# A change to a kernel

A Trainium2 kernel in raw Bass. Each change is traced through the code before it is run; then its result is given, and at the end why.

## The inputs

The reference program's inputs, by name, type and shape:

~~~text
x: float32 [32, 32, 256]
itok_B_0_7: int32 [32]
fside_8xS_0: float32 [8, 32]
itok_B_0_3: int32 [32]
itok_B_1_198: int32 [32]
L0_cond_weights: float32 [8, 32, 32]
L1_cond_weights: float32 [8, 32, 32]
L2_cond_W_base: float32 [256, 256]
L2_cond_Wt: float32 [256, 256]
L2_cond_A: float32 [4, 16, 256]
L2_cond_B_w: float32 [4, 256, 16]
L2_cond_Wp: float32 [256, 256]
L2_cond_scaling: float32 [4]
L3_cond_weights: float32 [200, 32, 32]
~~~

## The kernel

This version passes the check below.

~~~python
import concourse.bass as bass
from concourse import mybir
from contextlib import ExitStack
B, C, T = 32, 32, 256
SUBJECTS, CONDITIONS = 8, 200
EXPERTS, RANK = 4, 16
P = 128
J = P // C
G = B // J
KC = T // P
ER = EXPERTS * RANK
R4 = P // B
C8 = C // R4
SROWS = SUBJECTS * R4
QW = C + R4
SW = 2 * C8 * C + C
def cond_resid(nc, idx_col, idx_row, subj, const, ab, wtp, x, wb, w3, out):
    fp32, i32 = mybir.dt.float32, mybir.dt.int32
    ALU = mybir.AluOpType
    with ExitStack() as ctx:
        def sb(name, shape, dt=fp32):
            return ctx.enter_context(nc.sbuf_tensor(name, shape, dt))
        def sem(name):
            return ctx.enter_context(nc.semaphore(name))
        cond_col = sb("cond_col", [P, 2], i32)
        cond_rows = sb("cond_rows", [P, 1], i32)
        rows_sb = sb("rows_sb", [P, 2 * B], i32)
        subj_sb = sb("subj_sb", [SROWS + R4, SW + P])
        const_sb = sb("const_sb", [P, 3 + C + P])
        ab_sb = sb("ab_sb", [P, KC, 2, ER])
        wtp_sb = sb("wtp_sb", [P, 2, KC, T])
        x_sb = sb("x_sb", [P, G, T])
        m_sb = sb("m_sb", [P, KC, T])
        subject_of, expert_of, scale_of = (const_sb[:, i:i + 1] for i in range(3))
        eye_c = const_sb[:, 3:3 + C]
        eye_p = const_sb[:, 3 + C:3 + C + P]
        table = subj_sb[:, 0:SW]
        onehot = subj_sb[:, SW:SW + P]
        w3_rows = sb("w3_rows", [P, C8 * C])
        l3raw = sb("l3raw", [P, G, C])
        l3 = sb("l3", [P, G, C])
        l10 = sb("l10", [P, G, SW // C * R4])
        qt = sb("qt", [P, G, QW])
        bd = sb("bd", [P, G, P])
        ql3 = sb("ql3", [P, G, C])
        ones = sb("ones", [P, P])
        cb = sb("cb", [P, G, J, C])
        x2t = sb("x2t", [P, G, KC, P])
        gt = sb("gt", [P, KC, ER])
        h = sb("h", [ER, T])
        mask = sb("mask", [ER, B])
        z = sb("z", [ER, G * P])
        y = sb("y", [P, G, T])
        bank = [ctx.enter_context(nc.psum_tensor(f"bank{i}", [P, 512], fp32)) for i in range(8)]
        sel_ps = bank[0][:, 0:2 * C8 * C]
        selb_ps = bank[1][:, 0:C]
        qt_ps = bank[1][:, C:C + G * QW].rearrange("p (g c) -> p g c", g=G)
        gt_ps = bank[2][:, 0:KC * ER].rearrange("p (k n) -> p k n", k=KC)
        h_ps = bank[2][0:ER, T:2 * T]
        p_ps = bank[3][:, 0:G * C].rearrange("p (g d) -> p g d", g=G)
        c_ps = [bank[4 + j][:, 0:G * C] for j in range(J)]
        a_ps = [bank[0], bank[1], bank[2], bank[3]]
        z_ps = [bank[4], bank[5]]
        y_ps = [bank[6], bank[7], bank[0], bank[1], bank[2], bank[3]]
        cond_loaded, rows_loaded, subj_loaded, const_loaded = map(sem, ("cond_l", "rows_l", "subj_l", "const_l"))
        ab_loaded, wt_loaded, wp_loaded, wb_loaded, w3_loaded = map(sem, ("ab_l", "wt_l", "wp_l", "wb_l", "w3_l"))
        x_loaded = [sem(f"x_l{i}") for i in range(2)]
        stored = sem("stored")
        ones_done, bd_cleared, cond_rows_done = sem("ones_done"), sem("bd_cleared"), sem("cond_rows_done")
        onehot_done, sel_done, l10_done = sem("onehot_done"), sem("sel_done"), sem("l10_done")
        qt_mm, qt_done, l3raw_done, l3_done = sem("qt_mm"), sem("qt_done"), sem("l3raw_done"), sem("l3_done")
        p_mm, bd_act, bd_dve, ql3_done = sem("p_mm"), sem("bd_act"), sem("bd_dve"), sem("ql3_done")
        c_mm, c_done = sem("c_mm"), sem("c_done")
        gh_mm, gh_done, m_done, mask_done = sem("gh_mm"), sem("gh_done"), sem("m_done"), sem("mask_done")
        a_mm, x2t_done, z_mm, z_done = sem("a_mm"), sem("x2t_done"), sem("z_mm"), sem("z_done")
        y_mm, y_act, y_dve = sem("y_mm"), sem("y_act"), sem("y_dve")
        block = ctx.enter_context(nc.Block())
        HALF = G // 2
        @block.sync
        def _(sp):
            sp.dma_start(cond_col[:, :], idx_col).then_inc(cond_loaded, 16)
            sp.dma_start(rows_sb[:, :], idx_row.partition_broadcast(P)).then_inc(rows_loaded, 16)
            sp.dma_start(const_sb[:, :], const).then_inc(const_loaded, 16)
            sp.dma_start(wtp_sb[:, 0], wtp[:, 0]).then_inc(wt_loaded, 16)
            sp.dma_start(x_sb[:, 0:HALF], x[:, 0:HALF]).then_inc(x_loaded[0], 16)
            sp.dma_start(x_sb[:, HALF:G], x[:, HALF:G]).then_inc(x_loaded[1], 16)
            for n in range(G // 2):
                sp.wait_ge(y_act, n + 1)
                sp.wait_ge(y_dve, n + 1)
                sp.dma_start(out[:, 2 * n:2 * n + 2], y[:, 2 * n:2 * n + 2]).then_inc(stored, 16)
            sp.wait_ge(stored, 16 * (G // 2))
        @block.gpsimd
        def _(pool):
            nc.gpsimd.memset(ones[:, :], 1.0).then_inc(ones_done, 1)
            nc.gpsimd.memset(bd[:, :, :], 0.0).then_inc(bd_cleared, 1)
            pool.wait_ge(cond_loaded, 16)
            nc.gpsimd.tensor_scalar(cond_rows[:, :], cond_col[:, 0:1], float(R4), cond_col[:, 1:2],
                                    ALU.mult, ALU.add).then_inc(cond_rows_done, 1)
            pool.wait_ge(cond_rows_done, 1)
            pool.indirect_dma_start(w3_rows[:, :], None, w3,
                                    bass.IndirectOffsetOnAxis(ap=cond_rows[:, :], axis=0)).then_inc(w3_loaded, 16)
            pool.wait_ge(wb_loaded, 16)
            pool.wait_ge(const_loaded, 16)
            for k in range(KC):
                diag = m_sb[:, k, k * P:(k + 1) * P]
                nc.gpsimd.tensor_tensor(diag, diag, eye_p, ALU.add).then_inc(m_done, 1)
        @block.scalar
        def _(act):
            act.dma_start(subj_sb[:, :], subj).then_inc(subj_loaded, 16)
            act.dma_start(ab_sb[:, :, :, :], ab).then_inc(ab_loaded, 16)
            act.dma_start(wtp_sb[:, 1], wtp[:, 1]).then_inc(wp_loaded, 16)
            act.dma_start(m_sb[:, :, :], wb).then_inc(wb_loaded, 16)
            act.wait_ge(qt_mm, 1)
            nc.scalar.copy(qt[:, :, :], qt_ps).then_inc(qt_done, 1)
            act.wait_ge(gh_mm, 1)
            nc.scalar.copy(gt[:, :, :], gt_ps)
            nc.scalar.copy(h[:, :], h_ps).then_inc(gh_done, 1)
            act.wait_ge(p_mm, 1)
            act.wait_ge(bd_cleared, 1)
            for j in range(J // 2, J):
                q = slice(C * j, C * j + C)
                last = nc.scalar.copy(bd[q, :, q], p_ps[q])
            last.then_inc(bd_act, 1)
            for j in range(J):
                act.wait_ge(c_mm, j + 1)
                nc.scalar.copy(cb[:, :, j, :], c_ps[j].rearrange("p (g d) -> p g d", g=G)).then_inc(c_done, 1)
            for g in range(0, G, 2):
                act.wait_ge(y_mm, g + 1)
                nc.scalar.copy(y[:, g, :], y_ps[g % len(y_ps)][:, 0:T]).then_inc(y_act, 1)
        @block.vector
        def _(dve):
            dve.wait_ge(rows_loaded, 16)
            dve.wait_ge(subj_loaded, 16)
            dve.wait_ge(const_loaded, 16)
            pattern = onehot[0:SROWS, :].rearrange("p (b r) -> p b r", r=R4)
            nc.vector.scalar_tensor_tensor(
                out=pattern, in0=rows_sb[0:SROWS, 0:B].unsqueeze(2).broadcast_to([SROWS, B, R4]),
                scalar=subject_of[0:SROWS, :], in1=pattern, op0=ALU.is_equal, op1=ALU.mult).then_inc(onehot_done, 1)
            nc.vector.tensor_scalar(mask[:, :], rows_sb[0:ER, B:2 * B], expert_of[0:ER, :], scale_of[0:ER, :],
                                    ALU.is_equal, ALU.mult).then_inc(mask_done, 1)
            dve.wait_ge(sel_done, 1)
            blocks = l10[:, :, :].rearrange("p g (a b) -> p a g b", b=R4)
            nc.vector.transpose(blocks[:, 0:2 * C8], sel_ps.rearrange("p (a g b) -> p a g b", g=G, b=R4))
            nc.vector.transpose(blocks[:, 2 * C8:], selb_ps.rearrange("p (a g b) -> p a g b", g=G, b=R4)).then_inc(l10_done, 1)
            dve.wait_ge(w3_loaded, 16)
            nc.vector.transpose(l3raw[:, :, :].rearrange("p g (a b) -> p a g b", b=R4),
                                w3_rows[:, :].rearrange("p (a g b) -> p a g b", g=G, b=R4)).then_inc(l3raw_done, 1)
            dve.wait_ge(l3raw_done, 1)
            nc.vector.tensor_tensor(l3[:, :, :], l3raw[:, :, :], eye_c.unsqueeze(1).broadcast_to([P, G, C]),
                                    ALU.add).then_inc(l3_done, 1)
            dve.wait_ge(l3_done, 1)
            dve.wait_ge(qt_done, 1)
            nc.vector.tensor_tensor(ql3[:, :, :], l3[:, :, :], qt[:, :, C:C + 1].broadcast_to([P, G, C]),
                                    ALU.mult).then_inc(ql3_done, 1)
            dve.wait_ge(p_mm, 1)
            dve.wait_ge(bd_cleared, 1)
            for j in range(J // 2):
                q = slice(C * j, C * j + C)
                last = nc.vector.tensor_copy(bd[q, :, q], p_ps[q])
            last.then_inc(bd_dve, 1)
            dve.wait_ge(c_done, J)
            for n in range(G // 2):
                dve.wait_ge(a_mm, n + 1)
                pair = slice(2 * n, 2 * n + 2)
                bias = cb[:, pair].rearrange("p g j d -> p g (j d)").unsqueeze(2).broadcast_to([P, 2, KC, P])
                nc.vector.tensor_tensor(x2t[:, pair], a_ps[n][:, :].rearrange("p (g k n) -> p g k n", g=2, k=KC),
                                        bias, ALU.add).then_inc(x2t_done, 1)
            for n in range(2):
                dve.wait_ge(z_mm, n + 1)
                dve.wait_ge(mask_done, 1)
                half = slice(HALF * P * n, HALF * P * (n + 1))
                nc.vector.tensor_tensor(
                    z[:, half].rearrange("p (b d) -> p b d", d=C),
                    z_ps[n][0:ER, :].rearrange("p (b d) -> p b d", d=C),
                    mask[:, B // 2 * n:B // 2 * (n + 1)].unsqueeze(2).broadcast_to([ER, B // 2, C]),
                    ALU.mult).then_inc(z_done, 1)
            for g in range(1, G, 2):
                dve.wait_ge(y_mm, g + 1)
                nc.vector.tensor_copy(y[:, g, :], y_ps[g % len(y_ps)][:, 0:T]).then_inc(y_dve, 1)
        @block.tensor
        def _(pe):
            mm = nc.tensor.matmul
            pe.wait_ge(onehot_done, 1)
            mm(sel_ps, onehot, table[:, 0:2 * C8 * C], start=True, stop=True)
            mm(selb_ps, onehot, table[:, 2 * C8 * C:SW], start=True, stop=True).then_inc(sel_done, 1)
            pe.wait_ge(l10_done, 1)
            for g in range(G):
                for j in range(J):
                    q = slice(C * j, C * j + C)
                    last = mm(qt_ps[q, g, :], l10[q, g, 0:C], l10[q, g, C:C + QW],
                              start=True, stop=True, tile_position=(C * j, C * j))
            last.then_inc(qt_mm, 1)
            pe.wait_ge(ab_loaded, 16)
            pe.wait_ge(wt_loaded, 16)
            for k in range(KC):
                for c in range(KC):
                    mm(gt_ps[:, k, :], wtp_sb[:, 0, c, k * P:(k + 1) * P], ab_sb[:, c, 0, :],
                       start=(c == 0), stop=(c == KC - 1))
            pe.wait_ge(wp_loaded, 16)
            for c in range(KC):
                last = mm(h_ps, ab_sb[:, c, 1, :], wtp_sb[:, 1, c, :], start=(c == 0), stop=(c == KC - 1))
            last.then_inc(gh_mm, 1)
            pe.wait_ge(qt_done, 1)
            pe.wait_ge(l3_done, 1)
            for g in range(G):
                for j in range(J):
                    q = slice(C * j, C * j + C)
                    last = mm(p_ps[q, g, :], qt[q, g, 0:C], l3[q, g, :], start=True, stop=True,
                              tile_position=(C * j, C * j))
            last.then_inc(p_mm, 1)
            pe.wait_ge(ones_done, 1)
            pe.wait_ge(ql3_done, 1)
            for j in range(J):
                q = slice(C * j, C * j + C)
                mm(c_ps[j], ones[q, :], ql3[q, :, :], start=True, stop=True,
                   tile_position=(C * j, 0)).then_inc(c_mm, 1)
            pe.wait_ge(bd_act, 1)
            pe.wait_ge(bd_dve, 1)
            pe.wait_ge(gh_done, 1)
            for n in range(G // 2):
                if n % 2 == 0:
                    pe.wait_ge(x_loaded[n // 2], 16)
                for g in range(2 * n, 2 * n + 2):
                    for k in range(KC):
                        at = ((g % 2) * KC + k) * P
                        last = mm(a_ps[n][:, at:at + P], x_sb[:, g, k * P:(k + 1) * P], bd[:, g, :],
                                  start=True, stop=True)
                last.then_inc(a_mm, 1)
            pe.wait_ge(c_done, J)
            for n in range(2):
                pe.wait_ge(x2t_done, G // 4 * (n + 1))
                for k in range(KC):
                    last = mm(z_ps[n][0:ER, :], gt[:, k, :], x2t[:, HALF * n:HALF * (n + 1), k, :],
                              start=(k == 0), stop=(k == KC - 1))
                last.then_inc(z_mm, 1)
            pe.wait_ge(m_done, KC)
            for g in range(G):
                if g >= len(y_ps):
                    pe.wait_ge(y_dve if g % 2 else y_act, (g - len(y_ps)) // 2 + 1)
                acc = y_ps[g % len(y_ps)][:, 0:T]
                for k in range(KC):
                    mm(acc, x2t[:, g, k, :], m_sb[:, k, :], start=(k == 0), stop=False)
                if g % HALF == 0:
                    pe.wait_ge(z_done, g // HALF + 1)
                mm(acc, z[:, P * g:P * (g + 1)], h[:, :], start=False, stop=True).then_inc(y_mm, 1)
def kernel(**inputs):
    import numpy as _np
    import concourse.bacc as _bacc
    from concourse import mybir as _mybir
    from concourse.bass_utils import run_bass_kernel_spmd as _run
    a = {k: _np.asarray(v) for k, v in inputs.items()}
    f32 = a["x"].dtype
    w0 = a["L0_cond_weights"].reshape(SUBJECTS, C8, R4, C).transpose(0, 2, 1, 3).reshape(SROWS, C8 * C)
    w1 = a["L1_cond_weights"].reshape(SUBJECTS, C, C8, R4).transpose(0, 3, 2, 1).reshape(SROWS, C8 * C)
    bias = _np.repeat(a["fside_8xS_0"], R4, axis=0)
    eye = _np.eye(C, dtype=f32).reshape(C8, R4, C).transpose(1, 0, 2).reshape(R4, C8 * C)
    table = _np.concatenate([_np.concatenate([w1, w0, bias], 1),
                             _np.concatenate([eye, eye, _np.zeros((R4, C), f32)], 1)], 0)
    pattern = _np.tile(_np.eye(R4, dtype=f32), (SUBJECTS + 1, B))
    part = _np.arange(P)
    scale = _np.tile(_np.repeat(a["L2_cond_scaling"], RANK), P // ER)[:, None]
    const = _np.concatenate([(part // R4)[:, None].astype(f32), (part % ER // RANK)[:, None].astype(f32), scale,
                             _np.tile(_np.eye(C, dtype=f32), (J, 1)), _np.eye(P, dtype=f32)], 1)
    def by_partition(m):
        return m.reshape(KC, P, -1).transpose(1, 0, 2)
    def jg(idx):
        return idx.reshape(G, J).T.reshape(B)
    cond = jg(a["itok_B_1_198"])
    arrays = {
        "idx_col": _np.stack([_np.repeat(cond, R4), (part % R4).astype(cond.dtype)], 1),
        "idx_row": _np.concatenate([jg(a["itok_B_0_7"]), a["itok_B_0_3"]]),
        "subj": _np.concatenate([table, pattern], 1),
        "const": const,
        "ab": _np.stack([by_partition(a["L2_cond_A"].reshape(ER, T).T),
                         by_partition(a["L2_cond_B_w"].transpose(1, 0, 2).reshape(T, ER))], 2),
        "wtp": _np.stack([by_partition(a["L2_cond_Wt"]), by_partition(a["L2_cond_Wp"].T)], 1),
        "x": a["x"].reshape(G, J, C, T).transpose(1, 2, 0, 3).reshape(P, G, T),
        "wb": by_partition(a["L2_cond_W_base"].T),
        "w3": a["L3_cond_weights"].transpose(0, 2, 1).reshape(CONDITIONS, C8, R4, C)
              .transpose(0, 2, 1, 3).reshape(CONDITIONS * R4, C8 * C),
    }
    arrays = {f"in_{k}": _np.ascontiguousarray(v) for k, v in arrays.items()}
    nc = _bacc.Bacc("TRN2", target_bir_lowering=False, num_devices=1)
    args = [nc.dram_tensor(k, v.shape, _mybir.dt.from_np(v.dtype), kind="ExternalInput").ap()
            for k, v in arrays.items()]
    out = nc.dram_tensor("out_y", (P, G, T), _mybir.dt.from_np(f32), kind="ExternalOutput").ap()
    cond_resid(nc, *args, out)
    r = _run(nc, [arrays], core_ids=[0])
    y = r.results[0]["out_y"]
    return y.reshape(J, C, G, T).transpose(2, 0, 1, 3).reshape(B, C, T)
~~~

## The check

Each version is built for the chip and then run in the instruction-level simulator with its race detector on. The run must end, and the outputs must be finite and agree with the reference within bounds. A version can fail by a data race, a semaphore race, a deadlock, NaN or inf, wrong values, a read of memory that it has not written, or a refusal by the build. The simulator fills memory that was never written with NaN and refuses most reads of bytes that still belong to an earlier tile.

## Change 1, to the kernel above

~~~diff
--- before.py
+++ after.py
@@ -14,8 +14,11 @@
 SROWS = SUBJECTS * R4
 QW = C + R4
 SW = 2 * C8 * C + C
-def cond_resid(nc, idx_col, idx_row, subj, const, ab, wtp, x, wb, w3, out):
-    fp32, i32 = mybir.dt.float32, mybir.dt.int32
+HALF = G // 2
+CW = 2 + C + P + KC * 2 * ER
+WARM = (8, 2)
+def cond_resid(nc, idx_col, idx_row, subj, const, wtp, x, wb, w3, out):
+    fp32, fp32r, bf16, i32 = mybir.dt.float32, mybir.dt.float32r, mybir.dt.bfloat16, mybir.dt.int32
     ALU = mybir.AluOpType
     with ExitStack() as ctx:
         def sb(name, shape, dt=fp32):
@@ -25,17 +28,18 @@
         cond_col = sb("cond_col", [P, 2], i32)
         cond_rows = sb("cond_rows", [P, 1], i32)
         rows_sb = sb("rows_sb", [P, 2 * B], i32)
-        subj_sb = sb("subj_sb", [SROWS + R4, SW + P])
-        const_sb = sb("const_sb", [P, 3 + C + P])
-        ab_sb = sb("ab_sb", [P, KC, 2, ER])
+        subj_sb = sb("subj_sb", [SROWS + R4, SW + P + 1])
+        const_sb = sb("const_sb", [P, CW])
         wtp_sb = sb("wtp_sb", [P, 2, KC, T])
         x_sb = sb("x_sb", [P, G, T])
         m_sb = sb("m_sb", [P, KC, T])
-        subject_of, expert_of, scale_of = (const_sb[:, i:i + 1] for i in range(3))
-        eye_c = const_sb[:, 3:3 + C]
-        eye_p = const_sb[:, 3 + C:3 + C + P]
         table = subj_sb[:, 0:SW]
         onehot = subj_sb[:, SW:SW + P]
+        subject_of = subj_sb[:, SW + P:SW + P + 1]
+        expert_of, scale_of = const_sb[:, 0:1], const_sb[:, 1:2]
+        eye_c = const_sb[:, 2:2 + C]
+        eye_p = const_sb[:, 2 + C:2 + C + P]
+        ab_sb = const_sb[:, 2 + C + P:CW].rearrange("p (c w n) -> p c w n", c=KC, w=2)
         w3_rows = sb("w3_rows", [P, C8 * C])
         l3raw = sb("l3raw", [P, G, C])
         l3 = sb("l3", [P, G, C])
@@ -43,47 +47,60 @@
         qt = sb("qt", [P, G, QW])
         bd = sb("bd", [P, G, P])
         ql3 = sb("ql3", [P, G, C])
+        ql3_hi = sb("ql3_hi", [P, G, C], fp32r)
+        ql3_lo = sb("ql3_lo", [P, G, C], fp32r)
         ones = sb("ones", [P, P])
+        ones_r = sb("ones_r", [P, P], fp32r)
         cb = sb("cb", [P, G, J, C])
         x2t = sb("x2t", [P, G, KC, P])
+        x2t_hi = sb("x2t_hi", [P, G, KC, P], fp32r)
+        x2t_lo = sb("x2t_lo", [P, G, KC, P], fp32r)
+        m_hi = sb("m_hi", [P, KC, T], fp32r)
+        m_lo = sb("m_lo", [P, KC, T], fp32r)
         gt = sb("gt", [P, KC, ER])
-        h = sb("h", [ER, T])
-        mask = sb("mask", [ER, B])
-        z = sb("z", [ER, G * P])
+        h = sb("h", [P, T])
+        mask = sb("mask", [P, B // 2])
+        z = sb("z", [P, HALF * P])
         y = sb("y", [P, G, T])
+        warm = sb("warm", [P, 512], bf16)
         bank = [ctx.enter_context(nc.psum_tensor(f"bank{i}", [P, 512], fp32)) for i in range(8)]
         sel_ps = bank[0][:, 0:2 * C8 * C]
         selb_ps = bank[1][:, 0:C]
-        qt_ps = bank[1][:, C:C + G * QW].rearrange("p (g c) -> p g c", g=G)
-        gt_ps = bank[2][:, 0:KC * ER].rearrange("p (k n) -> p k n", k=KC)
-        h_ps = bank[2][0:ER, T:2 * T]
-        p_ps = bank[3][:, 0:G * C].rearrange("p (g d) -> p g d", g=G)
-        c_ps = [bank[4 + j][:, 0:G * C] for j in range(J)]
-        a_ps = [bank[0], bank[1], bank[2], bank[3]]
-        z_ps = [bank[4], bank[5]]
-        y_ps = [bank[6], bank[7], bank[0], bank[1], bank[2], bank[3]]
+        qt_ps = [bank[n][:, 64:64 + HALF * QW].rearrange("p (g c) -> p g c", g=HALF) for n in (1, 2)]
+        p_ps = [bank[n][:, 0:HALF * C].rearrange("p (g d) -> p g d", g=HALF) for n in (3, 0)]
+        gt_ps = bank[6][:, 0:KC * ER].rearrange("p (k n) -> p k n", k=KC)
+        h_ps = bank[7][:, 0:T]
+        warm_ps = bank[7]
+        c_ps = [bank[i][:, 0:G * C] for i in (1, 2, 4, 5)]
+        a_ps = [bank[i] for i in (6, 3, 0, 1)]
+        z_ps = bank[4]
+        y_ps = [bank[i] for i in (5, 2, 7, 6, 3, 0, 1)]
         cond_loaded, rows_loaded, subj_loaded, const_loaded = map(sem, ("cond_l", "rows_l", "subj_l", "const_l"))
-        ab_loaded, wt_loaded, wp_loaded, wb_loaded, w3_loaded = map(sem, ("ab_l", "wt_l", "wp_l", "wb_l", "w3_l"))
+        wtp_loaded, wb_loaded, w3_loaded = map(sem, ("wtp_l", "wb_l", "w3_l"))
         x_loaded = [sem(f"x_l{i}") for i in range(2)]
         stored = sem("stored")
-        ones_done, bd_cleared, cond_rows_done = sem("ones_done"), sem("bd_cleared"), sem("cond_rows_done")
+        warm_set, ones_done, ones_r_done = sem("warm_set"), sem("ones_done"), sem("ones_r_done")
+        bd_cleared, cond_rows_done = sem("bd_cleared"), sem("cond_rows_done")
         onehot_done, sel_done, l10_done = sem("onehot_done"), sem("sel_done"), sem("l10_done")
         qt_mm, qt_done, l3raw_done, l3_done = sem("qt_mm"), sem("qt_done"), sem("l3raw_done"), sem("l3_done")
-        p_mm, bd_act, bd_dve, ql3_done = sem("p_mm"), sem("bd_act"), sem("bd_dve"), sem("ql3_done")
-        c_mm, c_done = sem("c_mm"), sem("c_done")
-        gh_mm, gh_done, m_done, mask_done = sem("gh_mm"), sem("gh_done"), sem("m_done"), sem("mask_done")
-        a_mm, x2t_done, z_mm, z_done = sem("a_mm"), sem("x2t_done"), sem("z_mm"), sem("z_done")
+        p_mm, bd_act, bd_dve = sem("p_mm"), sem("bd_act"), sem("bd_dve")
+        ql3_done, ql3_hi_done, ql3_lo_done = sem("ql3_done"), sem("ql3_hi_done"), sem("ql3_lo_done")
+        c_mm, c_act, c_dve = sem("c_mm"), sem("c_act"), sem("c_dve")
+        gt_mm, h_mm, gh_done, mask_done = sem("gt_mm"), sem("h_mm"), sem("gh_done"), sem("mask_done")
+        m_done, m_hi_done, m_lo_done = sem("m_done"), sem("m_hi_done"), sem("m_lo_done")
+        a_mm, x2t_done, x2t_hi_done, x2t_lo_done = map(sem, ("a_mm", "x2t_done", "x2t_hi_done", "x2t_lo_done"))
+        z_mm, z_done = sem("z_mm"), sem("z_done")
         y_mm, y_act, y_dve = sem("y_mm"), sem("y_act"), sem("y_dve")
         block = ctx.enter_context(nc.Block())
-        HALF = G // 2
         @block.sync
         def _(sp):
             sp.dma_start(cond_col[:, :], idx_col).then_inc(cond_loaded, 16)
             sp.dma_start(rows_sb[:, :], idx_row.partition_broadcast(P)).then_inc(rows_loaded, 16)
-            sp.dma_start(const_sb[:, :], const).then_inc(const_loaded, 16)
-            sp.dma_start(wtp_sb[:, 0], wtp[:, 0]).then_inc(wt_loaded, 16)
-            sp.dma_start(x_sb[:, 0:HALF], x[:, 0:HALF]).then_inc(x_loaded[0], 16)
-            sp.dma_start(x_sb[:, HALF:G], x[:, HALF:G]).then_inc(x_loaded[1], 16)
+            sp.dma_start(wtp_sb[:, :], wtp).then_inc(wtp_loaded, 16)
+            for n in range(2):
+                tiles = slice(HALF * n, HALF * (n + 1))
+                sp.dma_start(x_sb[:, tiles], x[:, tiles]).then_inc(x_loaded[n], 16)
+            sp.dma_start(m_sb[:, :, :], wb).then_inc(wb_loaded, 16)
             for n in range(G // 2):
                 sp.wait_ge(y_act, n + 1)
                 sp.wait_ge(y_dve, n + 1)
@@ -91,8 +108,6 @@
             sp.wait_ge(stored, 16 * (G // 2))
         @block.gpsimd
         def _(pool):
-            nc.gpsimd.memset(ones[:, :], 1.0).then_inc(ones_done, 1)
-            nc.gpsimd.memset(bd[:, :, :], 0.0).then_inc(bd_cleared, 1)
             pool.wait_ge(cond_loaded, 16)
             nc.gpsimd.tensor_scalar(cond_rows[:, :], cond_col[:, 0:1], float(R4), cond_col[:, 1:2],
                                     ALU.mult, ALU.add).then_inc(cond_rows_done, 1)
@@ -107,41 +122,59 @@
         @block.scalar
         def _(act):
             act.dma_start(subj_sb[:, :], subj).then_inc(subj_loaded, 16)
-            act.dma_start(ab_sb[:, :, :, :], ab).then_inc(ab_loaded, 16)
-            act.dma_start(wtp_sb[:, 1], wtp[:, 1]).then_inc(wp_loaded, 16)
-            act.dma_start(m_sb[:, :, :], wb).then_inc(wb_loaded, 16)
-            act.wait_ge(qt_mm, 1)
-            nc.scalar.copy(qt[:, :, :], qt_ps).then_inc(qt_done, 1)
-            act.wait_ge(gh_mm, 1)
-            nc.scalar.copy(gt[:, :, :], gt_ps)
+            act.dma_start(const_sb[:, :], const).then_inc(const_loaded, 16)
+            act.wait_ge(ones_done, 1)
+            nc.scalar.copy(ones_r[:, :], ones[:, :]).then_inc(ones_r_done, 1)
+            for n in range(2):
+                act.wait_ge(qt_mm, n + 1)
+                nc.scalar.copy(qt[:, HALF * n:HALF * (n + 1), :], qt_ps[n]).then_inc(qt_done, 1)
+            act.wait_ge(ql3_done, 1)
+            nc.scalar.copy(ql3_hi[:, :, :], ql3[:, :, :]).then_inc(ql3_hi_done, 1)
+            act.wait_ge(bd_cleared, 1)
+            for n in range(2):
+                act.wait_ge(p_mm, n + 1)
+                for j in range(J // 2, J):
+                    q = slice(C * j, C * j + C)
+                    last = nc.scalar.copy(bd[q, HALF * n:HALF * (n + 1), q], p_ps[n][q])
+                last.then_inc(bd_act, 1)
+            for j in range(0, J, 2):
+                act.wait_ge(c_mm, j + 1)
+                nc.scalar.copy(cb[:, :, j, :], c_ps[j].rearrange("p (g d) -> p g d", g=G)).then_inc(c_act, 1)
+            act.wait_ge(gt_mm, 1)
+            nc.scalar.copy(gt[:, :, :], gt_ps).then_inc(gh_done, 1)
+            act.wait_ge(h_mm, 1)
             nc.scalar.copy(h[:, :], h_ps).then_inc(gh_done, 1)
-            act.wait_ge(p_mm, 1)
-            act.wait_ge(bd_cleared, 1)
-            for j in range(J // 2, J):
-                q = slice(C * j, C * j + C)
-                last = nc.scalar.copy(bd[q, :, q], p_ps[q])
-            last.then_inc(bd_act, 1)
-            for j in range(J):
-                act.wait_ge(c_mm, j + 1)
-                nc.scalar.copy(cb[:, :, j, :], c_ps[j].rearrange("p (g d) -> p g d", g=G)).then_inc(c_done, 1)
+            act.wait_ge(m_done, KC)
+            nc.scalar.copy(m_hi[:, :, :], m_sb[:, :, :]).then_inc(m_hi_done, 1)
+            for n in range(G // 2):
+                pair = slice(2 * n, 2 * n + 2)
+                act.wait_ge(x2t_done, n + 1)
+                nc.scalar.copy(x2t_hi[:, pair], x2t[:, pair]).then_inc(x2t_hi_done, 1)
             for g in range(0, G, 2):
                 act.wait_ge(y_mm, g + 1)
                 nc.scalar.copy(y[:, g, :], y_ps[g % len(y_ps)][:, 0:T]).then_inc(y_act, 1)
         @block.vector
         def _(dve):
+            nc.vector.memset(warm[:, :], 0.0).then_inc(warm_set, 1)
+            nc.vector.memset(ones[:, :], 1.0).then_inc(ones_done, 1)
+            nc.vector.memset(bd[:, :, :], 0.0).then_inc(bd_cleared, 1)
             dve.wait_ge(rows_loaded, 16)
             dve.wait_ge(subj_loaded, 16)
-            dve.wait_ge(const_loaded, 16)
             pattern = onehot[0:SROWS, :].rearrange("p (b r) -> p b r", r=R4)
             nc.vector.scalar_tensor_tensor(
                 out=pattern, in0=rows_sb[0:SROWS, 0:B].unsqueeze(2).broadcast_to([SROWS, B, R4]),
                 scalar=subject_of[0:SROWS, :], in1=pattern, op0=ALU.is_equal, op1=ALU.mult).then_inc(onehot_done, 1)
-            nc.vector.tensor_scalar(mask[:, :], rows_sb[0:ER, B:2 * B], expert_of[0:ER, :], scale_of[0:ER, :],
-                                    ALU.is_equal, ALU.mult).then_inc(mask_done, 1)
+            dve.wait_ge(const_loaded, 16)
+            for n in range(2):
+                q = slice(ER * n, ER * n + ER)
+                nc.vector.tensor_scalar(mask[q, :], rows_sb[q, B + B // 2 * n:B + B // 2 * (n + 1)],
+                                        expert_of[q, :], scale_of[q, :],
+                                        ALU.is_equal, ALU.mult).then_inc(mask_done, 1)
             dve.wait_ge(sel_done, 1)
             blocks = l10[:, :, :].rearrange("p g (a b) -> p a g b", b=R4)
             nc.vector.transpose(blocks[:, 0:2 * C8], sel_ps.rearrange("p (a g b) -> p a g b", g=G, b=R4))
-            nc.vector.transpose(blocks[:, 2 * C8:], selb_ps.rearrange("p (a g b) -> p a g b", g=G, b=R4)).then_inc(l10_done, 1)
+            nc.vector.transpose(blocks[:, 2 * C8:],
+                                selb_ps.rearrange("p (a g b) -> p a g b", g=G, b=R4)).then_inc(l10_done, 1)
             dve.wait_ge(w3_loaded, 16)
             nc.vector.transpose(l3raw[:, :, :].rearrange("p g (a b) -> p a g b", b=R4),
                                 w3_rows[:, :].rearrange("p (a g b) -> p a g b", g=G, b=R4)).then_inc(l3raw_done, 1)
@@ -149,100 +182,153 @@
             nc.vector.tensor_tensor(l3[:, :, :], l3raw[:, :, :], eye_c.unsqueeze(1).broadcast_to([P, G, C]),
                                     ALU.add).then_inc(l3_done, 1)
             dve.wait_ge(l3_done, 1)
-            dve.wait_ge(qt_done, 1)
+            dve.wait_ge(qt_done, 2)
             nc.vector.tensor_tensor(ql3[:, :, :], l3[:, :, :], qt[:, :, C:C + 1].broadcast_to([P, G, C]),
                                     ALU.mult).then_inc(ql3_done, 1)
-            dve.wait_ge(p_mm, 1)
             dve.wait_ge(bd_cleared, 1)
-            for j in range(J // 2):
-                q = slice(C * j, C * j + C)
-                last = nc.vector.tensor_copy(bd[q, :, q], p_ps[q])
-            last.then_inc(bd_dve, 1)
-            dve.wait_ge(c_done, J)
-            for n in range(G // 2):
+            for n in range(2):
+                dve.wait_ge(p_mm, n + 1)
+                for j in range(J // 2):
+                    q = slice(C * j, C * j + C)
+                    last = nc.vector.tensor_copy(bd[q, HALF * n:HALF * (n + 1), q], p_ps[n][q])
+                last.then_inc(bd_dve, 1)
+                if n == 0:
+                    dve.wait_ge(ql3_hi_done, 1)
+                    nc.vector.tensor_tensor(ql3_lo[:, :, :], ql3[:, :, :], ql3_hi[:, :, :].bitcast(fp32),
+                                            ALU.subtract).then_inc(ql3_lo_done, 1)
+            for j in range(1, J, 2):
+                dve.wait_ge(c_mm, j + 1)
+                nc.vector.tensor_copy(cb[:, :, j, :], c_ps[j].rearrange("p (g d) -> p g d", g=G)).then_inc(c_dve, 1)
+            dve.wait_ge(c_act, J // 2)
+            dve.wait_ge(c_dve, J // 2)
+            def add_bias(n):
                 dve.wait_ge(a_mm, n + 1)
                 pair = slice(2 * n, 2 * n + 2)
                 bias = cb[:, pair].rearrange("p g j d -> p g (j d)").unsqueeze(2).broadcast_to([P, 2, KC, P])
                 nc.vector.tensor_tensor(x2t[:, pair], a_ps[n][:, :].rearrange("p (g k n) -> p g k n", g=2, k=KC),
                                         bias, ALU.add).then_inc(x2t_done, 1)
-            for n in range(2):
-                dve.wait_ge(z_mm, n + 1)
-                dve.wait_ge(mask_done, 1)
-                half = slice(HALF * P * n, HALF * P * (n + 1))
-                nc.vector.tensor_tensor(
-                    z[:, half].rearrange("p (b d) -> p b d", d=C),
-                    z_ps[n][0:ER, :].rearrange("p (b d) -> p b d", d=C),
-                    mask[:, B // 2 * n:B // 2 * (n + 1)].unsqueeze(2).broadcast_to([ER, B // 2, C]),
-                    ALU.mult).then_inc(z_done, 1)
+            def low_part(n):
+                dve.wait_ge(x2t_hi_done, n + 1)
+                pair = slice(2 * n, 2 * n + 2)
+                nc.vector.tensor_tensor(x2t_lo[:, pair], x2t[:, pair], x2t_hi[:, pair].bitcast(fp32),
+                                        ALU.subtract).then_inc(x2t_lo_done, 1)
+            add_bias(0)
+            dve.wait_ge(m_hi_done, 1)
+            nc.vector.tensor_tensor(m_lo[:, :, :], m_sb[:, :, :], m_hi[:, :, :].bitcast(fp32),
+                                    ALU.subtract).then_inc(m_lo_done, 1)
+            add_bias(1)
+            low_part(0)
+            add_bias(2)
+            low_part(1)
+            add_bias(3)
+            low_part(2)
+            dve.wait_ge(z_mm, 1)
+            dve.wait_ge(mask_done, 2)
+            nc.vector.tensor_tensor(z[:, :].rearrange("p (b d) -> p b d", d=C),
+                                    z_ps[:, :].rearrange("p (b d) -> p b d", d=C),
+                                    mask[:, :].unsqueeze(2).broadcast_to([P, B // 2, C]), ALU.mult).then_inc(z_done, 1)
+            low_part(3)
             for g in range(1, G, 2):
                 dve.wait_ge(y_mm, g + 1)
                 nc.vector.tensor_copy(y[:, g, :], y_ps[g % len(y_ps)][:, 0:T]).then_inc(y_dve, 1)
         @block.tensor
         def _(pe):
             mm = nc.tensor.matmul
+            def keep_warm(n):
+                for _ in range(n):
+                    mm(warm_ps[:, :], warm[:, 0:P], warm[:, :], start=True, stop=True)
+            pe.wait_ge(warm_set, 1)
+            keep_warm(WARM[0])
             pe.wait_ge(onehot_done, 1)
             mm(sel_ps, onehot, table[:, 0:2 * C8 * C], start=True, stop=True)
             mm(selb_ps, onehot, table[:, 2 * C8 * C:SW], start=True, stop=True).then_inc(sel_done, 1)
+            keep_warm(WARM[1])
             pe.wait_ge(l10_done, 1)
             for g in range(G):
                 for j in range(J):
                     q = slice(C * j, C * j + C)
-                    last = mm(qt_ps[q, g, :], l10[q, g, 0:C], l10[q, g, C:C + QW],
+                    last = mm(qt_ps[g // HALF][q, g % HALF, :], l10[q, g, 0:C], l10[q, g, C:C + QW],
                               start=True, stop=True, tile_position=(C * j, C * j))
-            last.then_inc(qt_mm, 1)
-            pe.wait_ge(ab_loaded, 16)
-            pe.wait_ge(wt_loaded, 16)
+                if g % HALF == HALF - 1:
+                    last.then_inc(qt_mm, 1)
+            pe.wait_ge(const_loaded, 16)
+            pe.wait_ge(wtp_loaded, 16)
             for k in range(KC):
                 for c in range(KC):
-                    mm(gt_ps[:, k, :], wtp_sb[:, 0, c, k * P:(k + 1) * P], ab_sb[:, c, 0, :],
-                       start=(c == 0), stop=(c == KC - 1))
-            pe.wait_ge(wp_loaded, 16)
-            for c in range(KC):
-                last = mm(h_ps, ab_sb[:, c, 1, :], wtp_sb[:, 1, c, :], start=(c == 0), stop=(c == KC - 1))
-            last.then_inc(gh_mm, 1)
-            pe.wait_ge(qt_done, 1)
+                    last = mm(gt_ps[:, k, :], wtp_sb[:, 0, c, k * P:(k + 1) * P], ab_sb[:, c, 0, :],
+                              start=(c == 0), stop=(c == KC - 1))
+            last.then_inc(gt_mm, 1)
             pe.wait_ge(l3_done, 1)
             for g in range(G):
+                if g % HALF == 0:
+                    pe.wait_ge(qt_done, g // HALF + 1)
                 for j in range(J):
                     q = slice(C * j, C * j + C)
-                    last = mm(p_ps[q, g, :], qt[q, g, 0:C], l3[q, g, :], start=True, stop=True,
+                    last = mm(p_ps[g // HALF][q, g % HALF, :], qt[q, g, 0:C], l3[q, g, :], start=True, stop=True,
                               tile_position=(C * j, C * j))
-            last.then_inc(p_mm, 1)
-            pe.wait_ge(ones_done, 1)
-            pe.wait_ge(ql3_done, 1)
+                if g % HALF == HALF - 1:
+                    last.then_inc(p_mm, 1)
+            for c in range(KC):
+                for n in range(2):
+                    last = mm(h_ps[ER * n:ER * n + ER, :], ab_sb[:, c, 1, :], wtp_sb[:, 1, c, :],
+                              start=(c == 0), stop=(c == KC - 1), tile_position=(0, ER * n))
+            last.then_inc(h_mm, 1)
+            pe.wait_ge(ones_r_done, 1)
+            pe.wait_ge(ql3_hi_done, 1)
+            pe.wait_ge(ql3_lo_done, 1)
             for j in range(J):
                 q = slice(C * j, C * j + C)
-                mm(c_ps[j], ones[q, :], ql3[q, :, :], start=True, stop=True,
+                mm(c_ps[j], ones_r[q, :], ql3_hi[q, :, :], start=True, stop=False, tile_position=(C * j, 0))
+                mm(c_ps[j], ones_r[q, :], ql3_lo[q, :, :], start=False, stop=True,
                    tile_position=(C * j, 0)).then_inc(c_mm, 1)
-            pe.wait_ge(bd_act, 1)
-            pe.wait_ge(bd_dve, 1)
             pe.wait_ge(gh_done, 1)
             for n in range(G // 2):
                 if n % 2 == 0:
                     pe.wait_ge(x_loaded[n // 2], 16)
+                    pe.wait_ge(bd_act, n // 2 + 1)
+                    pe.wait_ge(bd_dve, n // 2 + 1)
+                if n == 3:
+                    pe.wait_ge(c_act, J // 2)
                 for g in range(2 * n, 2 * n + 2):
                     for k in range(KC):
                         at = ((g % 2) * KC + k) * P
                         last = mm(a_ps[n][:, at:at + P], x_sb[:, g, k * P:(k + 1) * P], bd[:, g, :],
                                   start=True, stop=True)
                 last.then_inc(a_mm, 1)
-            pe.wait_ge(c_done, J)
-            for n in range(2):
-                pe.wait_ge(x2t_done, G // 4 * (n + 1))
+            pe.wait_ge(gh_done, 2)
+            pe.wait_ge(c_dve, J // 2)
+            pe.wait_ge(x2t_done, G // 2)
+            for k in range(KC):
+                for n in range(2):
+                    last = mm(z_ps[ER * n:ER * n + ER, :], gt[:, k, :], x2t[:, HALF * n:HALF * (n + 1), k, :],
+                              start=(k == 0), stop=(k == KC - 1), tile_position=(0, ER * n))
+            last.then_inc(z_mm, 1)
+            pe.wait_ge(m_lo_done, 1)
+            def through_base(g):
+                if g % 2 == 0:
+                    pe.wait_ge(x2t_lo_done, g // 2 + 1)
+                if g >= len(y_ps):
+                    before = g - len(y_ps)
+                    pe.wait_ge(y_dve if before % 2 else y_act, before // 2 + 1)
                 for k in range(KC):
-                    last = mm(z_ps[n][0:ER, :], gt[:, k, :], x2t[:, HALF * n:HALF * (n + 1), k, :],
-                              start=(k == 0), stop=(k == KC - 1))
-                last.then_inc(z_mm, 1)
-            pe.wait_ge(m_done, KC)
-            for g in range(G):
-                if g >= len(y_ps):
-                    pe.wait_ge(y_dve if g % 2 else y_act, (g - len(y_ps)) // 2 + 1)
-                acc = y_ps[g % len(y_ps)][:, 0:T]
-                for k in range(KC):
-                    mm(acc, x2t[:, g, k, :], m_sb[:, k, :], start=(k == 0), stop=False)
-                if g % HALF == 0:
-                    pe.wait_ge(z_done, g // HALF + 1)
-                mm(acc, z[:, P * g:P * (g + 1)], h[:, :], start=False, stop=True).then_inc(y_mm, 1)
+                    acc = y_ps[g % len(y_ps)][:, 0:T]
+                    mm(acc, x2t_hi[:, g, k, :], m_hi[:, k, :], start=(k == 0), stop=False)
+                    mm(acc, x2t_hi[:, g, k, :], m_lo[:, k, :], start=False, stop=False)
+                    mm(acc, x2t_lo[:, g, k, :], m_hi[:, k, :], start=False, stop=False)
+            def through_adapter(g):
+                n = g // HALF
+                q = slice(ER * n, ER * n + ER)
+                at = g % HALF * P
+                mm(y_ps[g % len(y_ps)][:, 0:T], z[q, at:at + P], h[q, :],
+                   start=False, stop=True, tile_position=(ER * n, 0)).then_inc(y_mm, 1)
+            through_base(0)
+            through_base(1)
+            pe.wait_ge(z_done, 1)
+            through_adapter(0)
+            through_adapter(1)
+            for g in range(2, G):
+                through_base(g)
+                through_adapter(g)
 def kernel(**inputs):
     import numpy as _np
     import concourse.bacc as _bacc
@@ -259,20 +345,21 @@
     pattern = _np.tile(_np.eye(R4, dtype=f32), (SUBJECTS + 1, B))
     part = _np.arange(P)
     scale = _np.tile(_np.repeat(a["L2_cond_scaling"], RANK), P // ER)[:, None]
-    const = _np.concatenate([(part // R4)[:, None].astype(f32), (part % ER // RANK)[:, None].astype(f32), scale,
+    subject = (part[:SROWS + R4] // R4)[:, None].astype(f32)
+    const = _np.concatenate([(part % ER // RANK)[:, None].astype(f32), scale,
                              _np.tile(_np.eye(C, dtype=f32), (J, 1)), _np.eye(P, dtype=f32)], 1)
     def by_partition(m):
         return m.reshape(KC, P, -1).transpose(1, 0, 2)
+    ab = _np.stack([by_partition(a["L2_cond_A"].reshape(ER, T).T),
+                    by_partition(a["L2_cond_B_w"].transpose(1, 0, 2).reshape(T, ER))], 2)
     def jg(idx):
         return idx.reshape(G, J).T.reshape(B)
     cond = jg(a["itok_B_1_198"])
     arrays = {
         "idx_col": _np.stack([_np.repeat(cond, R4), (part % R4).astype(cond.dtype)], 1),
         "idx_row": _np.concatenate([jg(a["itok_B_0_7"]), a["itok_B_0_3"]]),
-        "subj": _np.concatenate([table, pattern], 1),
-        "const": const,
-        "ab": _np.stack([by_partition(a["L2_cond_A"].reshape(ER, T).T),
-                         by_partition(a["L2_cond_B_w"].transpose(1, 0, 2).reshape(T, ER))], 2),
+        "subj": _np.concatenate([table, pattern, subject], 1),
+        "const": _np.concatenate([const, ab.reshape(P, -1)], 1),
         "wtp": _np.stack([by_partition(a["L2_cond_Wt"]), by_partition(a["L2_cond_Wp"].T)], 1),
         "x": a["x"].reshape(G, J, C, T).transpose(1, 2, 0, 3).reshape(P, G, T),
         "wb": by_partition(a["L2_cond_W_base"].T),
~~~

### Trace

1. Hunks in order.
- Constants: `HALF`, `CW = 2+32+128+256 = 418`, `WARM`; the `ab` argument goes.
- `subj_sb` gains a column and `const_sb` absorbs `ab`.
- New SBUF: `ql3_hi/lo`, `ones_r`, `x2t_hi/lo`, `m_hi/lo` (fp32r) and `warm` (bf16). `h`, `mask` and `z` now span 128 partitions.
- PSUM: `qt_ps` in 1,2; `p_ps` in 3,0; `gt_ps` in 6; `h_ps` and `warm_ps` in 7; `c_ps` in 1,2,4,5; `a_ps` in 6,3,0,1; `z_ps` in 4; `y_ps` in 5,2,7,6,3,0,1.
- Semaphores: `c_done` and `gh_mm` are split; hi and lo ones are added.
- Sync loads `wtp` whole, then `x`, then `m_sb`. Pool loses both memsets.
- Scalar gains hi copies; Vector gains memsets, lo subtractions and odd `cb` copies.
- Tensor gains warming, fp32r products, a duplicated `h`, and `z` column tiles that hold the two halves.
- Host packs `subject` into `subj` and `ab` into `const`.

2. Packed shapes. SW = 2*8*32+32 = 544, so `subj_sb` is [36, 673]; the host gives 544+128+1. `subject_of` is column 672 with value `part // R4`. The host `const` is 1+1+32+128 = 162 columns plus `ab.reshape(P, -1)`, 2*2*64 = 256, total 418. The stack order is (c, w, n), matching `"p (c w n) -> p c w n"`. Both agree.

3. Does removing Vector's early const wait expose a read? The one-hot instruction reads `rows_sb` and `subj_sb`, both waited. `expert_of`, `scale_of` and `eye_c` come after `dve.wait_ge(const_loaded, 16)`. Tensor waits on `const_loaded` before reading `ab_sb`; Pool waits before `eye_p`. Closed.

4. First bank reuse. `sel_ps` fills bank 0 and `selb_ps` is bank 1 columns 0:32; Vector reads both before `l10_done`. The `qt` products go to columns 64:208 of banks 1 and 2. With g=3 `qt_mm` is 1 and Scalar reads bank 1 while Tensor writes bank 2; with g=7 it is 2. `p_ps[0]` is in bank 3 and `p_ps[1]` in bank 0, whose `sel_ps` reader preceded `l10_done` on Vector's strict FIFO. Scalar and Vector then read one `p_ps` bank together, but at partitions 64-127 and 0-63. The Trainium skill's PSUM page says different quadrants of one bank do not collide.

5. `c_ps` in banks 1,2,4,5. Were the `qt` readers finished? `pe.wait_ge(qt_done, g // HALF + 1)` reaches 2 at g=4, before c. Banks 4 and 5 are fresh. Scalar reads j=0,2 (banks 1,4), Vector j=1,3 (banks 2,5), each after `c_mm >= j+1`, while Tensor is on a later bank.

6. `a_ps`:
- n=0 is bank 6, whose `gt_ps` reader is covered by `gh_done >= 1`.
- n=1 is bank 3, covered by `bd_act, bd_dve >= 1`, taken at n=0.
- n=2 is bank 0, covered by both at 2.
- n=3 is bank 1, held by Scalar's j=0 copy, covered by `if n == 3: pe.wait_ge(c_act, J // 2)`.

7. `z_ps` in bank 4 follows c_ps[2], read by Scalar (`c_act` 2). For y, g=0 is bank 5 and g=1 bank 2, both read by Vector, covered by `c_dve >= 2`. g=2 is bank 7, `h_ps`, covered by `gh_done >= 2`. g=3..6 are banks 6,3,0,1, the four `a_ps`, covered by `x2t_done >= 4`. g=7 is bank 5 again: before = 0, so `y_act >= 1`, which is the g=0 copy. No bank is taken early.

8. Warming writes all of bank 7 from `warm`, zeroed before `warm_set`. `h_ps` is written later by the same engine, and the skill says matmuls complete in program order. It opens with `start=True`. Harmless.

9. Interleaved groups: h and z run c (or k) outside and n inside, so two groups are open in one bank. Does n=1's start clear n=0's bits? n=0 writes partitions 0-63, n=1 partitions 64-127. The PSUM page puts the zero region at bank × quadrants written, so the groups are independent. `tile_position=(0, 64)` matches the output start partition.

10. Adapter: for g=0..3, q=0:64; for g=4..7, q=64:128, at = (g%4)*128. `z[q, ...]` and `h[q, :]` both start at the row of `tile_position=(ER*n, 0)`. `h` holds both copies. `mask[64:128]` comes from `rows_sb[64:128, 48:64]`, samples 16..31, matching g=4..7, and `expert_of` uses `part % ER`. Values match the old split. The product accumulates after `start=(k == 0)` of the same bank.

A row tile at 64 following full-height products shares array rows 64-127 with them, and completion follows program order. Each adapter lands in its own bank except g=0 and g=7, which step 7 orders.

11. fp32r operands. Are both sides of each fp32r product written as fp32r? `ones_r`, `ql3_hi`, `m_hi` and `x2t_hi` come from `nc.scalar.copy`; the lo parts come from Vector `tensor_tensor` with fp32r output. All sources and results are in SBUF. Outputs start at partition 0 with N=256. The rounded hi and the subtraction use the same bits through `bitcast(fp32)`. The omitted product is lo·lo, second order in the rounding; ones are exact in fp32r. Any extra builder rule on fp32r with a 32-row tile, or on fp32r and fp32 in one group, is not stated by the Trainium skill; a residual risk remains.

12. New same-engine reads after writes. `ql3_lo` reads `ql3` after `ql3_hi_done`, which Scalar raises only after `ql3_done`. `low_part(n)` waits `x2t_hi_done >= n+1`, which follows `x2t_done >= n+1`. `m_lo` waits `m_hi_done`, which follows both `m_done`. The Vector bd memset is followed by `dve.wait_ge(bd_cleared, 1)`; Scalar waits it too. `cb` is read after `c_act` 2 and `c_dve` 2; z waits `mask_done` 2. All completion edges are present.

13. Tensor reads: x2t_hi pair g//2 is covered by `x2t_lo_done >= g//2+1`; m_hi and m_lo by `m_lo_done`; ones_r and ql3 parts by their three waits; z by `z_done`; gt and h by `gh_done` 2. Odd g reuses the pair wait of g-1.

14. Cycles. Scalar's `ql3_done` wait needs `l3_done` and `qt_done` 2, both earlier or independent. Scalar's gt copy follows c copies 0 and 2, needing `c_mm` 3. Tensor issues c before `gh_done`, and c needs ql3_hi (before Scalar's bd copies) and ql3_lo (after Vector's first bd half, `p_mm` 1). h is issued before c.

Vector's `m_hi_done` wait needs Pool's m_done and Scalar's earlier copies only. `add_bias(3)` needs a_mm 4, which needs no x2t. z needs x2t_done 4, before `low_part(2)`, whose x2t_hi_done 3 is independent of z. `low_part(3)` precedes Vector's y copies, and Tensor first needs it at g=6. At g=7 Tensor needs Scalar's y copy 0, free after x2t_hi(3). No cycle.

15. Semaphore counting: each split counter has one incrementing engine (`gh_done` Scalar twice, `mask_done` Vector twice, `c_act`, `c_dve` separate). DMA semaphores each have one transfer, apart from unchanged `stored`, whose only wait is for the total of 64.

16. No ordering, value or capacity fault was found. The riskiest new access is a_ps[3] over bank 1, closed by `pe.wait_ge(c_act, J // 2)`. The remaining doubt is build rules for fp32r row tiles. The forecast is a pass.

Verdict before the run: it passes the check (chance of passing: 83 in 100).

### Result

The version passed the check.

## Why change 1 passed

A near version failed with a data race:

~~~text
PsumBankConflict: PSUM bank conflict (core 0): PE WRITE(bank5) and the earlier Activation READ(bank5) both use PSUM bank 5, partitions 0-31, and nothing orders them: the earlier instruction is Activation instruction #20 and engine PE is only synchronized with Activation instructions through #19.
Prior Instruction I-121 : ACT TensorCopy wait:S[y_mm]>=1 out=[dt.float32@y_set:[[2048, 128], [1, 256]]] in=[dt.float32@bank5_set:[[512, 128], [1, 256]]]  update:S[y_act]++1
[cut]
~~~

From that version to this one:

~~~diff
--- before.py
+++ after.py
@@ -309,5 +309,6 @@
                     pe.wait_ge(x2t_lo_done, g // 2 + 1)
                 if g >= len(y_ps):
-                    pe.wait_ge(y_dve if g % 2 else y_act, (g - len(y_ps)) // 2 + 1)
+                    before = g - len(y_ps)
+                    pe.wait_ge(y_dve if before % 2 else y_act, before // 2 + 1)
                 for k in range(KC):
                     acc = y_ps[g % len(y_ps)][:, 0:T]
~~~

The easiest place to break is the reuse of a `y_ps` bank. Change 1 makes the list seven long, `bank[i] for i in (5, 2, 7, 6, 3, 0, 1)`, so only g=7 wraps, back to bank 5. That bank holds tile 0, and Scalar reads it, since `range(0, G, 2)` gives Scalar the even tiles. Tile 7 is odd, so the reader of the old tile has the other parity.

The passing lines are `before = g - len(y_ps)` and `pe.wait_ge(y_dve if before % 2 else y_act, before // 2 + 1)`. With before = 0 they wait for `y_act` at 1, which is the copy of tile 0.

The near version chose by `g % 2`. At g=7 it waited for `y_dve` at 1, which is Vector's copy of tile 1 out of bank 2. The message names the PE write to bank 5 against the Activation read with `wait:S[y_mm]>=1` and `update:S[y_act]++1`, the tile 0 copy. In the kernel before change 1 the list had six banks, so g and g-6 share parity and the old test picked the right semaphore.

The rule that an unordered pair from two different engines on one bank and the same partitions fails is the message's; the Trainium skill's PSUM page calls two engines on one bank and quadrant at once a hardware error. The other bank handovers are closed by their own waits, such as `c_act` before the last `a_ps` bank.

The trace in hindsight. The forecast was right. Step 7 decided it: it took g=7 to bank 5, computed before = 0 and found `y_act >= 1` as the g=0 copy, exactly the order the near version lacked. Step 16 named `a_ps[3]` over bank 1 as the riskiest access. The near run shows a failure at the bank 5 reuse instead. Recounted: `qt` columns 64:208, `CW` 418, `subj_sb` width 673 and the stored total 64 all hold. The doubt in step 11 about fp32r row tiles, and fp32r with fp32 in one group, rested on builder rules not printed; the result settles that this build and check accept them, and nothing about the chip.

To carry over. When a rotating list of PSUM banks changes length while its readers alternate between two engines by tile parity, take the semaphore and count from the tile that last held the bank, because an odd length flips the parity between new and old tile.
